# A change to a kernel

A Trainium2 kernel in raw Bass. Each change is traced through the code before it is run; then its result is given, and at the end why.

## The inputs

From the reference program:

~~~python
kernel_name = 'mk_flamingo_gated_d2_seqx_r2_3e72f8'
~~~

The reference program's inputs, by name, type and shape:

~~~text
x: float32 [2, 2048, 512]
ctx_1024: float32 [2, 154, 512]
mask_BxSxS2_ik0: int32 [2, 2048, 154]
g_xattn: float32 [2]
g_ffn: float32 [2]
L0_xattn_wq_w: float32 [512, 512]
L0_xattn_wk_w: float32 [512, 512]
L0_xattn_wv_w: float32 [512, 512]
L0_xattn_dense_w: float32 [512, 512]
L0_xattn_wq_b: float32 [512]
L0_xattn_wk_b: float32 [512]
L0_xattn_wv_b: float32 [512]
L0_xattn_dense_b: float32 [512]
L0_ffn_W1: float32 [512, 2048]
L0_ffn_b1: float32 [2048]
L0_ffn_W2: float32 [2048, 512]
L0_ffn_b2: float32 [512]
L1_xattn_Wq: float32 [512, 512]
L1_xattn_bq: float32 [512]
L1_xattn_Wk: float32 [512, 512]
L1_xattn_bk: float32 [512]
L1_xattn_Wv: float32 [512, 512]
L1_xattn_bv: float32 [512]
L1_xattn_qn_scale: float32 [512]
L1_xattn_qn_bias: float32 [512]
L1_xattn_kn_scale: float32 [512]
L1_xattn_kn_bias: float32 [512]
L1_xattn_vn_scale: float32 [512]
L1_xattn_vn_bias: float32 [512]
L1_xattn_Wo: float32 [512, 512]
L1_xattn_bo: float32 [512]
L1_ffn_w1: float32 [512, 2048]
L1_ffn_b1: float32 [2048]
L1_ffn_w2: float32 [2048, 512]
L1_ffn_b2: float32 [512]
~~~

## The kernel

This version passes the check below. Parts that the changes do not touch are left out, as marked.

~~~python
import concourse.bass as bass
from concourse import mybir
from concourse.alu_op_type import AluOpType as ALU
from contextlib import ExitStack
from dataclasses import dataclass
import math
import numpy as np
DT = mybir.dt
F32, F32R, BF16, F16, I32 = DT.float32, DT.float32r, DT.bfloat16, DT.float16, DT.int32
ACT = mybir.ActivationFunctionType
AX = mybir.AxisListType
B, S, D = 2, 2048, 512
KEYS, HEADS, DH = 154, 16, 32
INNER = 2048
P = 128
KT = D // P
MT = INNER // P
GH = P // DH
CHUNK = 512
QT = CHUNK // P
CPB = S // CHUNK
NCH = B * CPB
TAIL = KEYS - P
SLOT = 32
KPAD = P + SLOT
BIG = float(2.0 ** 100)
LN_EPS, HEAD_LN_EPS = 1e-5, 1e-6
ROUND_256 = float(1.5 * 2 ** 15)
# ... lines 29 to 38 left out
KEYS_AT = 29 * T2
MIDDLE = 42 * T2
LATE = 67 * T2
LAST = 95 * T2
ODD = 103 * T2
def hi_lo_matmul(nc, out, lhs, rhs, first, last):
    passes = ((0, 0), (0, 1), (1, 0))
    for n, (a, b) in enumerate(passes):
        done = nc.tensor.matmul(out, lhs[a], rhs[b], start=first and n == 0,
# ... lines 48 to 57 left out
class Named:
    def __init__(self, nc, ctx, prefix):
        self.nc, self.ctx, self.prefix, self.sems = nc, ctx, prefix, []
        ctx.callback(self.end)
    def end(self):
        self.nc.clear_and_free_semaphores(self.sems)
        self.nc.all_engine_barrier()
    def sb(self, name, shape, dt=F32):
        return self.ctx.enter_context(self.nc.sbuf_tensor(f"{self.prefix}_{name}", shape, dt))
    def ps(self, name, shape, dt=F32):
        return self.ctx.enter_context(self.nc.psum_tensor(f"{self.prefix}_{name}", shape, dt))
    def sem(self, name):
        self.sems.append(self.nc.alloc_semaphore(f"{self.prefix}_{name}"))
        return self.sems[-1]
class Place:
    def __init__(self, nc, prefix):
        self.nc, self.prefix = nc, prefix
    def at(self, name, offset, shape, dt=F32):
        with ExitStack() as skip:
            if offset:
                skip.enter_context(self.nc.sbuf_tensor(f"{self.prefix}_{name}_skip", [P, offset // 4], F32))
            return skip.enter_context(self.nc.sbuf_tensor(f"{self.prefix}_{name}", shape, dt))
    def small(self, offset, group):
        room = [offset]
        def place(name, shape):
            tensor = self.at(f"{group}_{name}", room[0], shape)
            room[0] += -(-4 * math.prod(shape[1:]) // 32) * 32
# ... lines 85 to 104 stand in the diff
        self.nc, self.given = nc, given
        self.src = dict(ctx0=w["ctxT"][0], ctx1=w["ctxT"][1], wk=w["wk"], wv=w["wv"], wq=w["wq"], wd=w["wd"])
        base = dict(ctx=MIDDLE + 13 * T2, wk=KEYS_AT, wv=LAST, wq=0, wd=LAST)
        self.hi, self.lo, self.raw = ({x: place.at(f"{x}_{y}", o + T8 * i, [P, KT * D], dt)
                                       for x, o in base.items()}
                                      for i, y, dt in ((0, "hi", F32R), (1, "lo", F32R), (1, "raw", F32)))
        half = KT * D // 2
        self.parts = dict(ctx0=[(0, half)], ctx1=[(half, 2 * half)], wk=[(0, half), (half, 2 * half)],
                          wv=[(0, 2 * half)], wq=[(0, 2 * half)], wd=[(0, 2 * half)])
# ... lines 114 to 119 stand in the diff
        return self.hi[name], self.lo[name]
    def after(self, name, half=-1):
# ... lines 122 to 134 stand in the diff
        for i, (a, b) in enumerate(self.parts[name]):
# ... lines 136 to 142 stand in the diff
        at = place.at
        keys = Keys(at("k_hi", KEYS_AT, [P, B, KT, KPAD], F32R),
                    at("k_lo", KEYS_AT + 5120, [P, B, KT, KPAD], F32R),
                    at("k_bd", BD_AT, [P, B, KT, GH, KEYS], F32R),
                    at("k_tail", KEYS_AT + 10240, [P, B, KT, SLOT]),
                    at("v_main", KEYS_AT + 18432, [P, B, D]),
                    at("v_tail", KEYS_AT + 22528, [P, B, KT, P]))
        ctx_v, wk_s, wv_s, wq, wd = (front.pair(x) for x in ("ctx", "wk", "wv", "wq", "wd"))
        ctx_v = [x[:, :].rearrange("p (b k c) -> p b k c", b=B, k=KT) for x in ctx_v]
        k_nat = at("k_nat", MIDDLE + 21 * T2, [P, 2 * B, D])
        v_nat = at("v_nat", LATE + 6 * T8, [P, B, D])
        kv_rows = at("kv_rows", LATE + 6 * T8 + 2 * T2, [P, 2, D])
# ... lines 155 to 170 left out
        pick = at("pick", MIDDLE + T2, [P, 2 * KT, P], F32R)
# ... lines 172 to 182 left out
        gate_bias = at("gate_bias", LATE + 4 * T8 + 3 * T2, [P, D])
        xg = at("xg", LATE + 6 * T8, [P, QT, D])
        e_main = at("e_main", ODD, [P, KT, DH])
        e_tail = at("e_tail", ODD + 512, [P, DH])
# ... lines 187 to 199 left out
        out_bias = at("out_bias", KEYS_AT + 3 * T8, [P, D])
        if norm:
# ... lines 202 to 205 left out
            y_at = at("y_at", LATE + 4 * T8, [P, QT, D])
# ... lines 207 to 209 left out
        hold, gather = small("hold", [P, 1]), small("gather", [P, HEADS])
# ... lines 211 to 219 left out
        bank = [n.ps(f"bank{i}", [P, 512]) for i in range(2)]
        score = n.ps("score", [P, GH + 2, 512])
        values, sums = score[:, GH, :], score[:, GH + 1, :]
        hid, tr = bank, [values, sums]
        s_lo = front.s_lo
        k_rows_in, v_rows_in, v_norm_in = n.sem("k_rows_in"), n.sem("v_rows_in"), n.sem("v_norm_in")
        kv_zeroed, kv_ps, kv_bias = n.sem("kv_zeroed"), n.sem("kv_ps"), n.sem("kv_bias")
        kv_st, kv_agg, kv_eps, kv_rs = (n.sem(s) for s in ("kv_st", "kv_agg", "kv_eps", "kv_rs"))
# ... lines 228 to 233 stand in the diff
        gate_bias_done, pick_done = n.sem("gate_bias_done"), n.sem("pick_done")
        x_stats, x_mv, x_eps, x_rstd, x_norm = (n.sem(s) for s in
                                                ("x_stats", "x_mv", "x_eps", "x_rstd", "x_norm"))
        xT_ps, xT_hi, xT_lo = n.sem("xT_ps"), n.sem("xT_hi"), n.sem("xT_lo")
        q_ps, q_hi, q_lo = n.sem("q_ps"), n.sem("q_hi"), n.sem("q_lo")
        q_row, q_st, q_agg, q_eps, q_rs, q_norm = (n.sem(s) for s in
                                                   ("q_row", "q_st", "q_agg", "q_eps", "q_rs", "q_norm"))
        qT_ps, q_filled = n.sem("qT_ps"), n.sem("q_filled")
        maskT_in_sem = [n.sem(f"maskT_in{i}") for i in range(2)]
        mask_done, maskT_done = n.sem("mask_done"), n.sem("maskT_done")
        seeded = n.sem("seeded")
        tail_v_ps, tail_v_dve, tail_v_act = (n.sem(s) for s in ("tail_v_ps", "tail_v_dve", "tail_v_act"))
        dve_seeded, act_seeded = n.sem("dve_seeded"), n.sem("act_seeded")
        max_ps, max_done, neg_ps, neg_done = (n.sem(s) for s in
                                              ("max_ps", "max_done", "neg_ps", "neg_done"))
        score_ps, exp_done = n.sem("score_ps"), n.sem("exp_done")
        c_ps, c_out, p_used, s_out = n.sem("c_ps"), n.sem("c_out"), n.sem("p_used"), n.sem("s_out")
        sT_ps, recip_done, widened, rT_ps, c_normed = (n.sem(s) for s in (
            "sT_ps", "recip_done", "widened", "rT_ps", "c_normed"))
        cT_hi, cT_lo = n.sem("cT_hi"), n.sem("cT_lo")
        y_ps, y_done, xg_done, stored = (n.sem(s) for s in ("y_ps", "y_done", "xg_done", "stored"))
        WB = 4
        w1_in, w2_in = ([n.sem(f"{x}_in{i}") for i in range(WB)] for x in ("w1", "w2"))
        w_hi, w_lo, w_lo_late = n.sem("w_hi"), n.sem("w_lo"), n.sem("w_lo_late")
        bias_in, bias_done = n.sem("bias_in"), n.sem("bias_done")
        h_ps, h_full, h_hi, h_lo = (n.sem(s) for s in ("h_ps", "h_full", "h_hi", "h_lo"))
        gridded, ends, slope, dist, lerp, added, rounded = (n.sem(s) for s in (
# ... lines 261 to 269 stand in the diff
        made = 1 if given else 0
        qT_of = lambda it: qT1 if norm or it % 2 else qT0
        src_v, mid_v, dst_v = (x.rearrange("(c q p) n -> c p q n", q=QT, p=P) for x in (src, mid, dst))
        w1_v = w["w1"].rearrange("(k p) (m c) -> m p k c", p=P, c=P)
        w2_v = w["w2"].rearrange("(m p) n -> m p n", p=P)
        n_consts = 128 if norm else 112
# ... lines 276 to 280 left out
        max_banks = lambda it, m: score[:, 2 * pair_of(it, m):2 * pair_of(it, m) + 2, 0:2 * KEYS]
# ... lines 282 to 292 left out
        def _(sp):
            def load(i):
                if i:
                    sp.wait_ge(xT_ps, KT * i)
                if i == last and given:
                    sp.wait_ge(front.stored, 16)
# ... lines 299 to 303 left out
                sp.dma_start(x_in[:, :, :], chunk).then_inc(x_loaded, 16)
# ... lines 305 to 309 left out
            def load_maskT(it):
                for i in range(2):
                    if it:
                        sp.wait_ge(maskT_done, 2 * it - 1 + i)
                    sp.dma_start(maskT_in[:, i, :], w["maskT"][it, i]).then_inc(maskT_in_sem[i], 16)
            def load_residual(i):
# ... lines 316 to 319 left out
                sp.dma_start(xg[:, :, :], src_v[i] if i < NCH else mid_v[i - NCH]).then_inc(xg_loaded, 16)
            def load_last_residual():
                sp.wait_ge(xT_ps, KT * (NCH + 1))
                sp.dma_start(x_in[:, :, :], src_v[last]).then_inc(last_loaded, 16)
            def store(i):
                if i < NCH:
                    sp.wait_ge(y_done, QT * i + QT)
                    sp.dma_start(mid_v[i], (x_in if i == last else xg)[:, :, :]).then_inc(stored, 16)
                else:
                    sp.wait_ge(yf_done, QT * (i - NCH) + QT)
                    final = ahead is not None and i == 2 * NCH - 1
                    sp.dma_start(dst_v[i - NCH], xg[:, :, :]).then_inc(ahead.stored if final else stored, 16)
# ... lines 332 to 343 left out
                    sp.wait_ge(w_hi, 2 * (m - WB) + 2)
                sp.dma_start(tw_raw[m][:, 1, :], w2_v[m]).then_inc(w2_in[m % WB], 16)
            if not given:
# ... lines 347 to 358 stand in the diff
            sp.dma_start(pick_raw[:, :, :], w["pick"]).then_inc(consts_in, 16)
            sp.dma_start(e_main[:, :, :], w["e_main"]).then_inc(consts_in, 16)
            sp.dma_start(e_tail[:, :], w["e_tail"]).then_inc(consts_in, 16)
            sp.dma_start(gather[:, :], w["gather"]).then_inc(consts_in, 16)
            sp.dma_start(gate_bias[:, :], w["bd_rows"]).then_inc(consts_in, 16)
            sp.dma_start(q_col[:, :, :], w["q_col"]).then_inc(consts_in, 16)
            sp.dma_start(b1[:, :], w["b1"]).then_inc(consts_in, 16)
            if norm:
                sp.dma_start(q_rows[:, :], w["bq_rows"]).then_inc(consts_in, 16)
# ... lines 368 to 377 left out
            for it in range(NCH):
# ... lines 379 to 388 left out
                if it == last:
                    for m in range(2, 2 + WB):
                        weights(m)
                    sp.dma_start(out_bias[:, :], w["b2_rows"]).then_inc(bias_in, 16)
# ... lines 393 to 401 left out
            for i in range(NCH, 2 * NCH):
                if i + 2 < 2 * NCH or (ahead and i + 2 == 2 * NCH):
                    load(i + 2)
                if ahead and i == 2 * NCH - 1:
                    for name, done in (("wq", 2), ("wk", 4), ("ctx0", 10), ("ctx1", 10)):
                        sp.wait_ge(h_used, MT * last + done)
                        ahead.load(sp, name)
                if ahead or i + 1 < 2 * NCH:
                    store(i)
                if i + 1 < 2 * NCH:
# ... lines 412 to 419 stand in the diff
        @block.gpsimd
        def _(pool):
            nc.gpsimd.memset(minus_half[:, :], -0.5).then_inc(zeroed, 1)
# ... lines 423 to 427 left out
            if norm:
# ... lines 429 to 431 left out
                nc.gpsimd.memset(grid_bias[:, 3:4], ROUND_256).then_inc(zeroed, 1)
                nc.gpsimd.memset(grid_bias[:, 4:5], -ROUND_256).then_inc(zeroed, 1)
# ... lines 434 to 439 left out
            def rstd_of(it, mv_done, eps_done, done, m, r, e):
                pool.wait_ge(mv_done, QT * it + QT)
                nc.gpsimd.tensor_tensor(r[:, :], m[:, :, 1], e, ALU.add).then_inc(eps_done, 1)
                pool.wait_ge(eps_done, it + 1)
                nc.gpsimd.tensor_tensor(r[:, :], r[:, :], minus_half[:, :], ALU.pow)\
                    .then_inc(done, 1)
# ... lines 446 to 449 left out
            def add_bias(i, rows):
# ... lines 451 to 455 left out
                nc.gpsimd.tensor_tensor(to[:, :, :], to[:, :, :],
                                        rows[:, :].unsqueeze(1).broadcast_to([P, QT, D]),
                                        ALU.add).then_inc(xg_done, 1)
# ... lines 459 to 467 left out
            def weights_lo(m):
                for i in range(2):
                    pool.wait_ge(w_hi, 2 * m + i + 1)
                    nc.gpsimd.tensor_tensor(tw_lo[m][:, i, :], tw_raw[m][:, i, :],
                                            tw_hi[m][:, i, :].bitcast(F32), ALU.subtract)\
                        .then_inc(w_lo, 1)
            def kv_rstd_of(u):
                pool.wait_ge(kv_agg, u + 1)
                nc.gpsimd.tensor_scalar(kv_rstd[:, u:u + 1], kv_mv[:, u, 1:2], HEAD_LN_EPS, None,
                                        ALU.add).then_inc(kv_eps, 1)
                pool.wait_ge(kv_eps, u + 1)
                nc.gpsimd.tensor_tensor(kv_rstd[:, u:u + 1], kv_rstd[:, u:u + 1], minus_half[:, 0:1],
                                        ALU.pow).then_inc(kv_rs, 1)
            if not given:
                x_rstd_of(0)
# ... lines 483 to 496 stand in the diff
                    widen(it - 1, range(RB))
                    add_bias(it - 1, gate_bias)
                    if norm:
                        widen(it - 1, range(RB, KT))
                if it == last:
                    add_bias(last, gate_bias)
# ... lines 503 to 525 left out
        def _(act):
            def pick_front():
                act.wait_ge(consts_in, n_consts)
# ... lines 529 to 532 left out
            def k_out_of(b):
                if norm:
                    act.wait_ge(k_col_done, 1)
                for t in range(KT):
                    act.wait_ge(kT_ps, b * KT + t // 2 * 2 + 2)
                    src = kT_bank(b, t)[:, (t % 2) * 256:(t % 2) * 256 + KPAD]
# ... lines 539 to 545 left out
            def k_hi_of(b):
                act.wait_ge(k_out, KT * b + KT)
                nc.scalar.activation(keys.hi[:, b, :, :], k_all[:, b, :, :], ACT.Copy).then_inc(k_hi, 1)
            def k_bd_of(b, js):
# ... lines 550 to 554 left out
                for j in js:
                    nc.scalar.activation(keys.bd[own_rows[j], b, :, j, :], k_all[own_rows[j], b, :, 0:KEYS],
                                         ACT.Copy).then_inc(bd_done, 1)
# ... lines 558 to 587 left out
            def q_front(it, ts):
                for t in ts:
                    q_fill(it, t)
                    q_hi_of(it, t)
# ... lines 592 to 616 left out
            def exps_main(it, t):
                if KT * it + t >= 2:
                    act.wait_ge(p_used, KT * it + t - 1)
                for j in range(GH):
                    act.wait_ge(score_ps, NS * it + KT + GH * t + j + 1)
                    nc.scalar.activation(p_main[:, t % 2, j, :], score[:, j, :], ACT.Exp)\
                        .then_inc(exp_done, 1)
# ... lines 624 to 633 left out
            def s_evict(it):
# ... lines 635 to 639 left out
                nc.scalar.activation(s_sb[:, :], sums[:, :], ACT.Copy).then_inc(s_out, 1)
            def cT_back(it, ts):
                if norm and it + 2 < NCH:
                    act.wait_ge(q_ps, KT * (it + 2) + KT)
                for t in ts:
                    act.wait_ge(c_normed, KT * it + t + 1)
# ... lines 646 to 699 left out
            if not norm:
                q_front(0, (2,))
            k_bd_of(0, (2, 3))
            if not norm:
                q_front(0, (3,))
            k_hi_of(0)
            if norm:
                act.wait_ge(zeroed, n_zero)
# ... lines 708 to 713 stand in the diff
                xT_front(it + 1, (0, 1))
                neg_front(it)
                xT_front(it + 1, (2, 3))
                exps_tail(it)
# ... lines 718 to 721 left out
                if not norm:
                    if more:
                        q_front(it + 1, (0,))
# ... lines 725 to 728 left out
                    if more:
                        q_front(it + 1, (1,))
                    else:
                        relu_hi(1)
                exps_main(it, 0)
                if norm:
                    seed_main(it, 1)
                if more and not norm:
                    q_front(it + 1, (2,))
                exps_main(it, 1)
# ... lines 739 to 747 stand in the diff
                if it and norm:
                    cT_back(it - 1, (0, 1))
                exps_main(it, 3)
                if it and not norm:
                    cT_back(it - 1, (0, 1))
                elif not it:
                    front.round_hi(act, "wd")
                if norm:
                    c_evict(it, 2)
                if more and norm:
                    q_front(it + 1, (0,))
# ... lines 759 to 799 left out
            for f in range(1, NCH):
                for m in range(MT):
# ... lines 802 to 812 left out
                        rounded_hi(u - 1)
                    if ahead and f == last and m in (8, 10, 15):
                        for name in {8: ("wq",), 10: ("wk",), 15: ("ctx0", "ctx1")}[m]:
# ... lines 816 to 822 stand in the diff
                    act.wait_ge(y_up, q + 1)
                    nc.scalar.activation(y_at[:, q, :], y_at[:, q, :], ACT.Identity,
                                         bias=grid_bias[:, 4:5]).then_inc(y_round, 1)
        @block.vector
        def _(dve):
            def norm_stats(it):
                dve.wait_ge(x_loaded, 16 * (it - made) + 16)
                for q in range(QT):
                    nc.vector.bn_stats(stats[:, q, :], x_in[:, q, :]).then_inc(x_stats, 1)
# ... lines 832 to 841 left out
            def mask_front(it):
# ... lines 843 to 845 left out
                nc.vector.tensor_scalar(mask_add[:, :, :], mask_in[:, :, :], 0, -BIG,
                                        ALU.is_equal, ALU.mult).then_inc(mask_done, 1)
            def maskT_front(it):
                for i, to in enumerate((mask_tail[:, :], mask_main[:, it % 2, :])):
# ... lines 850 to 855 left out
                    nc.vector.tensor_scalar(to, maskT_in[:, i, :], 0, -BIG, ALU.is_equal,
                                            ALU.mult).then_inc(maskT_done, 1)
            def seed_main(it, t):
                dve.wait_ge(maskT_done, 2 * it + 2)
                for j in range(GH - 1):
                    dve.wait_ge(exp_done, NS * it + GH * t + j + 1)
                    nc.vector.tensor_copy(score[:, j, :], mask_main[:, it % 2, :]).then_inc(dve_seeded, 1)
# ... lines 863 to 869 left out
            def q_low(it, ts):
                for t in ts:
                    hi, lo = qT_of(it)
                    dve.wait_ge(q_hi, KT * it + t + 1)
                    nc.vector.tensor_tensor(lo[:, t, :], q32[t][:, :], hi[:, t, :].bitcast(F32),
                                            ALU.subtract).then_inc(q_lo, 1)
# ... lines 876 to 899 left out
            def tail_values_out(it, t):
                dve.wait_ge(tail_v_ps, 3 * it + t)
                if it >= 2:
                    dve.wait_ge(cT_lo, KT * (it - 2) + t + 1)
                nc.vector.tensor_copy(c_sb[:, it % 2, t, :], score[:, t, :]).then_inc(tail_v_dve, 1)
            def c_add(it, t):
# ... lines 906 to 911 left out
                nc.vector.tensor_tensor(c, values, c, ALU.add).then_inc(c_out, 1)
            def c_back(it, ts):
                for t in ts:
                    u = KT * it + t
                    c = c_sb[:, it % 2, t, :]
                    if not norm:
                        dve.wait_ge(c_out, u + 1)
                    dve.wait_ge(rT_ps, u + 1)
                    nc.vector.tensor_tensor(c, c, bank[t % 2][:, :], ALU.mult).then_inc(c_normed, 1)
                    if t != ts[0]:
                        lo_of(it, t - 1)
                lo_of(it, ts[-1])
# ... lines 924 to 929 stand in the diff
                for t in ts:
                    lo_of(it, t)
            def lo_of(it, t):
                dve.wait_ge(cT_hi, KT * it + t + 1)
                nc.vector.tensor_tensor(cT[1][:, t, :], c_sb[:, it % 2, t, :],
                                        cT[0][:, t, :].bitcast(F32), ALU.subtract).then_inc(cT_lo, 1)
            def recip_of(it):
                dve.wait_ge(sT_ps, it + 1)
                s = sums[:, 0:QT * HEADS].rearrange("p (q t j) -> p q t j", q=QT, t=KT)
                nc.vector.reciprocal(rs[:, :, :, :].rearrange("p t q j -> p q t j"), s)\
                    .then_inc(recip_done, 1)
# ... lines 941 to 946 stand in the diff
            def weights_lo_late(m):
                for i in range(2):
                    dve.wait_ge(w_hi, 2 * m + i + 1)
                    nc.vector.tensor_tensor(tw_lo[m][:, i, :], tw_raw[m][:, i, :],
                                            tw_hi[m][:, i, :].bitcast(F32), ALU.subtract)\
                        .then_inc(w_lo_late, 1)
            def relu_lo(u):
                dve.wait_ge(h_hi, u + 1)
                nc.vector.tensor_tensor(h[1][u % HB][:, :], full[u % 2][:, :],
                                        h[0][u % HB][:, :].bitcast(F32), ALU.subtract)\
# ... lines 957 to 964 left out
            def gelu_parts(u):
# ... lines 966 to 971 left out
                nc.vector.tensor_tensor(at_next[s][:, :], at_next[s][:, :], at_grid[u % AB][:, :],
                                        ALU.subtract).then_inc(slope, 1)
# ... lines 974 to 987 left out
            def rounded_lo(u):
                dve.wait_ge(h_hi, u + 1)
                nc.vector.scalar_tensor_tensor(h[1][u % HB][:, :], at_grid[u % AB][:, :], -ROUND_256,
                                               h[0][u % HB][:, :].bitcast(F32), ALU.add,
                                               ALU.subtract).then_inc(h_lo, 1)
            def y_plain(f):
# ... lines 994 to 996 left out
                for q in range(QT):
                    if f == last:
                        dve.wait_ge(h_row, q + 1)
                    nc.vector.scalar_tensor_tensor(xg[:, q, :], score[:, q, :], gate_f, xg[:, q, :],
                                                   ALU.mult, ALU.add).then_inc(yf_done, 1)
            def y_add_bias(f):
                dve.wait_ge(bias_in, 16)
                dve.wait_ge(h_used, MT * f + MT)
                if f:
                    dve.wait_ge(yf_done, QT * f)
                for q in range(QT):
                    nc.vector.tensor_tensor(y_at[:, q, :], score[:, q, :], out_bias[:, :], ALU.add)\
                        .then_inc(y_bias, 1)
            def y_rounded(f, q):
                dve.wait_ge(y_bias, QT * f + q + 1)
                nc.vector.tensor_scalar(y_at[:, q, :], y_at[:, q, :], ROUND_256, ROUND_256, ALU.add,
                                        ALU.subtract).then_inc(y_round, 1)
                dve.wait_ge(y_round, QT * f + q + 1)
# ... lines 1015 to 1067 left out
            dve.wait_ge(consts_in, n_consts)
# ... lines 1069 to 1104 left out
            for it in range(last):
# ... lines 1106 to 1112 left out
                if norm:
# ... lines 1114 to 1118 left out
                    if it:
                        c_mult(it - 1, (0, 1))
# ... lines 1121 to 1123 left out
                    q_norm_stats(it + 1)
                    seed_main(it, 3)
                    q_norm_apply(it + 1)
                else:
# ... lines 1128 to 1141 stand in the diff
                    c_add(it, 2)
# ... lines 1143 to 1153 stand in the diff
                        q_low(it + 1, (m // 3,))
                    if it and m in (7, 11, 14):
                        y_back(it - 1, (m - 6) // 4)
                if it:
                    y_back(it - 1, 3)
                else:
# ... lines 1160 to 1162 left out
                    front.take_lo(dve, "wd")
# ... lines 1164 to 1204 left out
            for u in range(2, MT * NCH):
# ... lines 1206 to 1237 left out
                if f < last or ahead:
# ... lines 1239 to 1242 left out
                if ahead and f == last and m in (8, 11, 15):
                    for name in {8: ("wq",), 11: ("wk",), 15: ("ctx0", "ctx1")}[m]:
                        ahead.take_lo(dve, name)
            if norm:
                dve.wait_ge(xg_loaded, 16 * (NCH + last))
                gelu_parts(MT * NCH - 1)
# ... lines 1249 to 1264 stand in the diff
        def _(pe):
            q_free = q_filled
            def xT_front(i, ks):
# ... lines 1268 to 1273 stand in the diff
                    elif i == NCH + 1:
                        if k:
                            pe.wait_ge(recip_done, NCH)
                        else:
                            pe.wait_ge(c_out, KT * NCH)
# ... lines 1279 to 1286 left out
                    for q in range(QT):
                        done = nc.tensor.transpose(to[k % 2][:, q * P:(q + 1) * P],
                                                   x_in[:, q, k * P:(k + 1) * P], ident[:, :])
                    done.then_inc(xT_ps, 1)
            def kv_part(u, k):
                b, side = u % 4 // 2, u % 2
                if u == 0 and k in (0, 2):
                    pe.wait_ge(s_lo, max(front.after("wk", k // 2), front.after("ctx0")))
                elif u in (2, 4) and k == 0:
                    pe.wait_ge(s_lo, front.after("ctx1" if u == 2 else "wv"))
# ... lines 1297 to 1302 left out
                done = hi_lo_matmul(nc, kv_bank(u), lhs, rhs, k == 0, k == KT - 1)
                if k == KT - 1:
                    done.then_inc(kv_ps, 1)
            def kT_front(b):
# ... lines 1307 to 1309 left out
                for t in range(KT):
                    to, at = kT_bank(b, t), (t % 2) * 256
                    nc.tensor.transpose(to[:, at:at + P], k_nat[:, 2 * b, t * P:(t + 1) * P], ident[:, :])
                    nc.tensor.transpose(to[:, at + P:at + KPAD],
                                        k_nat[0:SLOT, 2 * b + 1, t * P:(t + 1) * P],
                                        ident[0:SLOT, 0:SLOT]).then_inc(kT_ps, 1)
            def q_front(it, ts):
                if it == 0:
                    pe.wait_ge(s_lo, front.after("wq"))
                pe.wait_ge(xT_lo, KT * it + KT)
                for t in ts:
                    if t >= 2:
                        pe.wait_ge(q_row if norm else q_filled, KT * it + t - 1)
                        if norm and it >= 2:
                            pe.wait_ge(c_normed, KT * (it - 2) + t - 1)
                    for k in range(KT):
                        if norm:
                            lhs = [x[:, k, t * P:(t + 1) * P] for x in xT]
                            rhs = [x[:, k * D:(k + 1) * D] for x in wq]
                        else:
                            lhs = [x[:, k * D + t * P:k * D + (t + 1) * P] for x in wq]
                            rhs = [x[:, k, :] for x in xT]
                        done = hi_lo_matmul(nc, bank[t % 2][:, :], lhs, rhs, k == 0, k == KT - 1)
                    done.then_inc(q_ps, 1)
            def qT_front(it, ts):
                pe.wait_ge(q_norm, QT * it + QT)
                for t in ts:
                    if t >= 2:
                        pe.wait_ge(q_filled, KT * it + t - 1)
                    elif it >= 2:
                        pe.wait_ge(c_normed, KT * (it - 2) + t + 3)
                    for q in range(QT):
                        done = nc.tensor.transpose(bank[t % 2][:, q * P:(q + 1) * P],
                                                   qn[:, q, t * P:(t + 1) * P], ident[:, :])
                    done.then_inc(qT_ps, 1)
            def max_of(it, m):
# ... lines 1346 to 1361 left out
                for a in range(2):
# ... lines 1363 to 1366 left out
                    done = nc.tensor.matmul(to, qT_of(it)[0][:, t, q * P:(q + 1) * P],
# ... lines 1368 to 1370 left out
            def neg_front(it):
# ... lines 1372 to 1376 left out
                for q in range(QT):
                    done = nc.tensor.transpose(sums[:, q * P:(q + 1) * P], maxes[:, q, :], ident[:, :])
# ... lines 1379 to 1401 left out
            def scores_main(it, t):
                b = it // CPB
                rows = [slice(DH * j, DH * (j + 1)) for j in range(GH)]
# ... lines 1405 to 1427 left out
            def tail_values(it):
# ... lines 1429 to 1436 left out
                for t in range(KT):
                    for j in range(GH):
                        c = own_rows[group_of(t, j)]
                        to = score[own_rows[j], t, :] if t else values[own_rows[j], :]
                        done = nc.tensor.matmul(to, keys.v_tail[c, b, t, own_rows[j]], p_tail[c, t, :],
                                                start=True, stop=t > 0, skip_group_check=True)
                    if t:
                        done.then_inc(tail_v_ps, 1)
            def values_of(it, t):
                b = it // CPB
                pe.wait_ge(exp_done, NS * it + KT + GH * (t + 1))
                if KT * it + t:
                    pe.wait_ge(c_out, KT * it + t)
                else:
                    pe.wait_ge(kv_bias, 8)
                if norm:
                    if t == 0 and it % CPB == 0:
                        pe.wait_ge(v_placed, V_COPIES * (b + 1))
                    for j in range(GH):
                        own = slice(DH * j, DH * (j + 1))
                        nc.tensor.matmul(values[own, :], keys.v_tail[:, b, t, own], p_tail[:, t, :],
                                         start=True, stop=False, skip_group_check=True)
                for j in range(GH):
                    head = GH * t + j
                    done = nc.tensor.matmul(values[DH * j:DH * (j + 1), :],
                                            keys.v_main[:, b, DH * head:DH * (head + 1)],
                                            p_main[:, t % 2, j, :], start=t > 0 and not norm, stop=True,
                                            skip_group_check=True)
                done.then_inc(c_ps, 1)
                if t == 0 and it:
                    pe.wait_ge(recip_done, it)
                for j in range(GH):
                    done = nc.tensor.matmul(sums[DH * j:DH * (j + 1), :], e_main[:, t, :],
                                            p_main[:, t % 2, j, :], start=t == 0,
                                            stop=t == KT - 1, skip_group_check=True)
                if t == 0:
                    for g in range(KT):
                        done = nc.tensor.matmul(sums[DH * g:DH * (g + 1), :], e_tail[:, :],
                                                p_tail[:, g, :], start=False, stop=False,
                                                skip_group_check=True)
                done.then_inc(p_used, 1)
            def sums_front(it):
# ... lines 1479 to 1481 left out
                for q in range(QT):
                    done = nc.tensor.matmul(sums[:, q * HEADS:(q + 1) * HEADS],
                                            s_sb[:, q * P:(q + 1) * P], gather[:, :],
                                            start=True, stop=True)
                done.then_inc(sT_ps, 1)
            def recips(it, ts):
                for t in ts:
# ... lines 1489 to 1497 left out
                    else:
                        pe.wait_ge(c_normed, KT * it + t - 1)
                    for q in range(QT):
                        done = nc.tensor.transpose(bank[t % 2][:, q * P:(q + 1) * P],
                                                   r_wide[:, t % RB, q, :],
                                                   ident[:, :])
# ... lines 1504 to 1511 stand in the diff
                    pe.wait_ge(y_done, QT * it + q - 1)
                elif k == 0 and norm and it + 2 < NCH:
                    pe.wait_ge(q_filled, KT * (it + 2) + q + 3)
                done = hi_lo_matmul(nc, bank[q % 2][:, :], [x[:, k, q * P:(q + 1) * P] for x in cT],
                                    [x[:, k * D:(k + 1) * D] for x in wd], k == 0, k == KT - 1)
                if k == KT - 1:
                    done.then_inc(y_ps, 1)
            def first_product(u):
# ... lines 1520 to 1531 left out
                for k in range(KT):
                    if m == 0 and f:
                        pe.wait_ge(xT_lo, KT * (NCH + f) + k + 1)
                    done = hi_lo_matmul(nc, hid[u % 2][:, :],
                                        [x[m][:, 0, k * P:(k + 1) * P] for x in (tw_hi, tw_lo)],
                                        [x[:, k, :] for x in xTf], k == 0, k == KT - 1)
                done.then_inc(h_ps, 1)
            def second_product(u):
# ... lines 1540 to 1543 left out
                for q in range(QT):
                    if m == 0 and f:
                        pe.wait_ge(y_bias if norm else yf_done, QT * (f - 1) + q + 1)
                    done = hi_lo_matmul(nc, score[:, q, :],
                                        [x[u % HB][:, q * P:(q + 1) * P] for x in h],
                                        [x[m][:, 1, :] for x in (tw_hi, tw_lo)], m == 0, m == MT - 1)
                    if u == MT * NCH - 1:
                        done.then_inc(h_row, 1)
                if u < MT * NCH - 1:
                    done.then_inc(h_used, 1)
# ... lines 1554 to 1577 left out
            for it in range(NCH):
                more = it < last
# ... lines 1580 to 1595 left out
                if more:
                    q_front(it + 1, (1,))
                else:
                    first_product(1)
                if not norm:
                    scores_main(it, 0)
                    if more:
                        q_front(it + 1, (2,))
                scores_main(it, 1)
# ... lines 1605 to 1617 stand in the diff
                if more and norm:
                    qT_front(it + 1, (0, 1))
                    values_of(it, 3)
                if it and not norm:
                    recips(it - 1, (2, 3))
                if more:
# ... lines 1624 to 1660 left out
            second_product(MT * NCH - 1)
def flamingo_kernel(nc, d, out):
    with ExitStack() as ctx:
        sb = lambda name, shape, dt=F32: ctx.enter_context(nc.sbuf_tensor(name, shape, dt))
# ... lines 1665 to 1683 stand in the diff
def kernel(**inputs):
    import concourse.bacc as bacc
    from concourse.bass_utils import run_bass_kernel_spmd
    a = {k: np.asarray(v) for k, v in inputs.items()}
    rows = lambda v: np.ascontiguousarray(np.broadcast_to(v, (P, v.shape[0])))
    cols = lambda v: np.ascontiguousarray(v.reshape(-1, P).T)
    f32 = a["x"].dtype
    d = {"x": a["x"].reshape(B * S, D), "ident": np.eye(P, dtype=f32)}
    d["gates"] = rows(np.concatenate([a["g_xattn"], a["g_ffn"]]))
    c = a["ctx_1024"].transpose(0, 2, 1)
    ctxT = np.zeros((B, D, 2 * P), f32)
# ... lines 1695 to 1701 left out
    maskT = np.zeros((NCH, 2, P, CHUNK), m.dtype)
# ... lines 1703 to 1706 left out
    pick = np.zeros((P, 2 * KT, P), f32)
    e_main = np.zeros((P, KT, DH), f32)
    e_tail = np.zeros((P, DH), f32)
    gather = np.zeros((P, HEADS), f32)
# ... lines 1711 to 1722 left out
    for layer, names in enumerate((("wq_w", "wk_w", "wv_w", "dense_w", "wq_b", "wk_b", "wv_b", "dense_b"),
                                   ("Wq", "Wk", "Wv", "Wo", "bq", "bk", "bv", "bo"))):
        wq, wk, wv, wd, bq, bk, bv, bd = (a[f"L{layer}_xattn_{x}"] for x in names)
        if layer == 0:
            wq, wk, wv, wd = (np.ascontiguousarray(x.T) for x in (wq, wk, wv, wd))
# ... lines 1728 to 1749 left out
~~~

## The check

Each version is built for the chip and then run in the instruction-level simulator with its race detector on. The run must end, and the outputs must be finite and agree with the reference within bounds. A version can fail by a data race, a semaphore race, a deadlock, NaN or inf, wrong values, a read of memory that it has not written, or a refusal by the build. The simulator fills memory that was never written with NaN and refuses most reads of bytes that still belong to an earlier tile.

## Change 1, to the kernel above

~~~diff
--- before.py
+++ after.py
@@ -85,20 +85,6 @@
             assert room[0] <= KEYS_AT
             return tensor
         return place
-def constants_phase(nc, ident, ident_bf, gates, ident_dram, gates_dram):
-    with ExitStack() as ctx:
-        n = Named(nc, ctx, "const")
-        loaded, cast = n.sem("loaded"), n.sem("cast")
-        block = ctx.enter_context(nc.Block())
-        @block.sync
-        def _(sp):
-            sp.dma_start(ident[:, :], ident_dram).then_inc(loaded, 16)
-            sp.dma_start(gates[:, :], gates_dram).then_inc(loaded, 16)
-        @block.scalar
-        def _(act):
-            act.wait_ge(loaded, 32)
-            nc.scalar.activation(gates[:, :], gates[:, :], ACT.Tanh).then_inc(cast, 1)
-            nc.scalar.activation(ident_bf[:, :], ident[:, :], ACT.Copy).then_inc(cast, 1)
 class Front:
     def __init__(self, nc, ctx, pre, w, given):
         n, place = Named(nc, ctx, pre + "front"), Place(nc, pre + "front")
@@ -114,6 +100,7 @@
         self.order = ("wq", "wk", "ctx0", "ctx1", "wv", "wd") if given else \
             ("ctx0", "wk", "ctx1", "wv", "wq", "wd")
         self.loaded = {x: n.sem(f"{x}_in") for x in self.order}
+        self.wk_second = None if given else n.sem("wk_second_in")
         self.s_hi, self.s_lo = n.sem("s_hi"), n.sem("s_lo")
         self.stored = n.sem("stored")
     def pair(self, name):
@@ -122,13 +109,21 @@
         ahead = sum(len(self.parts[x]) for x in self.order[:self.order.index(name)])
         return ahead + (len(self.parts[name]) if half < 0 else half + 1)
     def load(self, sp, name):
+        if name == "wk" and not self.given:
+            for (a, b), done, rows in zip(self.parts[name], (self.loaded[name], self.wk_second),
+                                          (self.src[name][0:D // 2], self.src[name][D // 2:D])):
+                sp.dma_start(self.raw[name][:, a:b].rearrange("p (k c) -> p k c", k=KT // 2),
+                             rows.rearrange("(k p) c -> p k c", p=P)).then_inc(done, 16)
+            return
         (a, _), (_, b) = self.parts[name][0], self.parts[name][-1]
         sp.dma_start(self.raw[name.rstrip("01")][:, a:b].rearrange("p (k c) -> p k c", k=KT),
                      self.src[name].rearrange("(k p) c -> p k c", p=P)).then_inc(self.loaded[name], 16)
     def round_hi(self, act, name):
         x = name.rstrip("01")
         act.wait_ge(self.loaded[name], 16)
-        for a, b in self.parts[name]:
+        for i, (a, b) in enumerate(self.parts[name]):
+            if i and name == "wk" and not self.given:
+                act.wait_ge(self.wk_second, 16)
             self.nc.scalar.activation(self.hi[x][:, a:b], self.raw[x][:, a:b], ACT.Copy).then_inc(self.s_hi, 1)
     def take_lo(self, dve, name):
         x = name.rstrip("01")
@@ -136,7 +131,7 @@
             dve.wait_ge(self.s_hi, self.after(name, i))
             self.nc.vector.tensor_tensor(self.lo[x][:, a:b], self.raw[x][:, a:b],
                                          self.hi[x][:, a:b].bitcast(F32), ALU.subtract).then_inc(self.s_lo, 1)
-def layer_phase(nc, pre, w, ident, ident_bf, gate, gate_f, norm, place, x_in, front, ahead, src,
+def layer_phase(nc, pre, w, ident, ident_bf, gates, gate, gate_f, norm, place, x_in, front, ahead, src,
                 mid, dst):
     with ExitStack() as ctx:
         n = Named(nc, ctx, pre + "lay")
@@ -228,6 +223,7 @@
         k_col_done, k_norm, kT_ps, k_out = (n.sem(s) for s in ("k_col_done", "k_norm", "kT_ps", "k_out"))
         k_hi, bd_done, k_lo = n.sem("k_hi"), n.sem("bd_done"), n.sem("k_lo")
         v_scaled, v_ready, v_placed = n.sem("v_scaled"), n.sem("v_ready"), n.sem("v_placed")
+        ident_in, gates_in, gates_ready = n.sem("ident_in"), n.sem("gates_in"), n.sem("gates_ready")
         consts_in, x_loaded, mask_loaded = n.sem("consts_in"), n.sem("x_loaded"), n.sem("mask_loaded")
         xg_loaded, last_loaded = n.sem("xg_loaded"), n.sem("last_loaded")
         zeroed, ones_set = n.sem("zeroed"), n.sem("ones_set")
@@ -261,9 +257,11 @@
             "gridded", "ends", "slope", "dist", "lerp", "added", "rounded"))
         h_used, h_row, y_up = n.sem("h_used"), n.sem("h_row"), n.sem("y_up")
         row_out = [n.sem(f"row_out{q}") for q in range(QT)]
+        last_rounded = n.sem("last_rounded")
         y_bias, y_round, yf_done = n.sem("y_bias"), n.sem("y_round"), n.sem("yf_done")
         block = ctx.enter_context(nc.Block())
         NS = HEADS + KT
+        LAST_ROWS = (0, 3, 1, 2)
         NM = KT * QT
         last = NCH - 1
         given = front.given
@@ -347,12 +345,15 @@
                 front.load(sp, "ctx0")
                 front.load(sp, "wk")
                 front.load(sp, "ctx1")
+                sp.dma_start(ident[:, :], w["ident"]).then_inc(ident_in, 16)
                 load(0)
             sp.dma_start(kv_rows[:, 0, :], w["bk_rows"]).then_inc(k_rows_in, 16)
             front.load(sp, "wv")
             if not given:
                 front.load(sp, "wq")
             sp.dma_start(kv_rows[:, 1, :], w["bv_rows"]).then_inc(v_rows_in, 16)
+            if not given:
+                sp.dma_start(gates[:, :], w["gates"]).then_inc(gates_in, 16)
             if norm:
                 sp.dma_start(k_col[:, 0, :], w["k_scale"]).then_inc(k_rows_in, 16)
                 sp.dma_start(k_col[:, 1, :], w["k_bias"]).then_inc(k_rows_in, 16)
@@ -412,8 +413,8 @@
                     load_residual(i + 1)
             sp.wait_ge(stored, 16 * (2 * NCH - 1))
             if not ahead:
-                for q in range(QT):
-                    sp.wait_ge(yf_done, QT * last + q + 1)
+                for n_done, q in enumerate(LAST_ROWS):
+                    sp.wait_ge(yf_done, QT * last + n_done + 1)
                     sp.dma_start(dst_v[last][:, q, :], xg[:, q, :]).then_inc(row_out[q], 16)
                 for q in range(QT):
                     sp.wait_ge(row_out[q], 16)
@@ -483,14 +484,16 @@
             if norm:
                 for u in range(4):
                     kv_rstd_of(u)
-            pool.wait_ge(consts_in, n_consts)
-            nc.gpsimd.tensor_scalar(gate_bias[:, :], gate_bias[:, :], gate, None, ALU.mult)\
-                .then_inc(gate_bias_done, 1)
             x_rstd_of(1)
             if norm:
                 q_rstd_of(0)
                 for u in range(4, 8):
                     kv_rstd_of(u)
+            pool.wait_ge(consts_in, n_consts)
+            if not given:
+                pool.wait_ge(gates_ready, 1)
+            nc.gpsimd.tensor_scalar(gate_bias[:, :], gate_bias[:, :], gate, None, ALU.mult)\
+                .then_inc(gate_bias_done, 1)
             pool.wait_ge(gate_bias_done, 1)
             for it in range(NCH):
                 if it:
@@ -708,6 +711,11 @@
                 q_front(0, range(KT))
             k_hi_of(1)
             k_bd_of(1, range(GH))
+            if not given:
+                act.wait_ge(ident_in, 16)
+                nc.scalar.activation(ident_bf[:, :], ident[:, :], ACT.Copy)
+                act.wait_ge(gates_in, 16)
+                nc.scalar.activation(gates[:, :], gates[:, :], ACT.Tanh).then_inc(gates_ready, 1)
             act.wait_ge(pick_done, 2)
             for it in range(NCH):
                 more = it < last
@@ -739,9 +747,9 @@
                 if norm:
                     seed_main(it, 2)
                 c_evict(it, 0)
+                exps_main(it, 2)
                 if more and not norm:
                     q_front(it + 1, (3,))
-                exps_main(it, 2)
                 if norm:
                     seed_main(it, 3)
                     c_evict(it, 1)
@@ -816,7 +824,7 @@
                             ahead.round_hi(act, name)
             if norm:
                 rounded_hi(MT * NCH - 1)
-                for q in range(QT):
+                for q in range(QT - 1):
                     act.wait_ge(y_bias, QT * last + q + 1)
                     nc.scalar.activation(y_at[:, q, :], y_at[:, q, :], ACT.Identity,
                                          bias=grid_bias[:, 3:4]).then_inc(y_up, 1)
@@ -924,6 +932,8 @@
             def c_mult(it, ts):
                 for t in ts:
                     c = c_sb[:, it % 2, t, :]
+                    if not norm:
+                        dve.wait_ge(c_out, KT * it + t + 1)
                     dve.wait_ge(rT_ps, KT * it + t + 1)
                     nc.vector.tensor_tensor(c, c, bank[t % 2][:, :], ALU.mult).then_inc(c_normed, 1)
             def c_low(it, ts):
@@ -941,6 +951,8 @@
             def y_back(it, q):
                 if q == 0:
                     dve.wait_ge(xg_done, it + 1)
+                    if it == 0 and not given:
+                        dve.wait_ge(gates_ready, 1)
                 dve.wait_ge(y_ps, QT * it + q + 1)
                 to = (x_in if it == last else xg)[:, q, :]
                 nc.vector.scalar_tensor_tensor(to, bank[q % 2][:, :], gate, to, ALU.mult, ALU.add).then_inc(y_done, 1)
@@ -1128,14 +1140,15 @@
                     tail_values_out(it, 1)
                     q_low(it + 1, (0, 1))
                     norm_stats(it + 2)
-                    q_low(it + 1, (2, 3))
+                    q_low(it + 1, (2,))
                     norm_apply(it + 2)
+                    q_low(it + 1, (3,))
                     c_add(it, 1)
                 if it and norm:
                     c_mult(it - 1, (2, 3))
                     c_low(it - 1, (0, 1))
                 elif it:
-                    c_back(it - 1, (0, 1))
+                    c_mult(it - 1, (0, 1))
                 if norm:
                     norm_apply(it + 2)
                 else:
@@ -1143,11 +1156,14 @@
                 if it and norm:
                     c_low(it - 1, (2, 3))
                 elif it:
-                    c_back(it - 1, (2, 3))
+                    c_mult(it - 1, (2, 3))
+                    c_low(it - 1, (0, 1))
                 if norm:
                     q_low(it + 1, (0, 1))
                 for m in range(NM):
                     max_of(it + 1, m)
+                    if m < 2 and it and not norm:
+                        c_low(it - 1, (m + 2,))
                     if m == 2 and not norm:
                         c_add(it, 3)
                     if m in (6, 9) and norm:
@@ -1249,16 +1265,20 @@
                 rounded_lo(MT * NCH - 2)
                 gelu_sum(MT * NCH - 1)
                 rounded_lo(MT * NCH - 1)
-                for q in range(QT + 1):
-                    if q < QT:
-                        dve.wait_ge(h_row, q + 1)
-                        nc.vector.tensor_tensor(y_at[:, q, :], score[:, q, :], out_bias[:, :], ALU.add)\
-                            .then_inc(y_bias, 1)
-                    if q:
-                        dve.wait_ge(y_round, QT * last + q)
-                        nc.vector.scalar_tensor_tensor(xg[:, q - 1, :], y_at[:, q - 1, :], gate_f,
-                                                       xg[:, q - 1, :], ALU.mult, ALU.add)\
-                            .then_inc(yf_done, 1)
+                for q in range(QT):
+                    dve.wait_ge(h_row, q + 1)
+                    nc.vector.tensor_tensor(y_at[:, q, :], score[:, q, :], out_bias[:, :], ALU.add)\
+                        .then_inc(y_bias, 1)
+                dve.wait_ge(y_bias, QT * NCH)
+                nc.vector.tensor_scalar(y_at[:, QT - 1, :], y_at[:, QT - 1, :], ROUND_256, ROUND_256,
+                                        ALU.add, ALU.subtract).then_inc(last_rounded, 1)
+                for q in LAST_ROWS:
+                    if q == QT - 1:
+                        dve.wait_ge(last_rounded, 1)
+                    else:
+                        dve.wait_ge(y_round, QT * last + q + 1)
+                    nc.vector.scalar_tensor_tensor(xg[:, q, :], y_at[:, q, :], gate_f, xg[:, q, :],
+                                                   ALU.mult, ALU.add).then_inc(yf_done, 1)
             else:
                 y_plain(last)
         @block.tensor
@@ -1268,6 +1288,8 @@
                 if i >= made:
                     pe.wait_ge(x_norm, QT * (i - made) + QT)
                 to = bank if i <= NCH else tr
+                if i == 0 and not given:
+                    pe.wait_ge(ident_in, 16)
                 for k in ks:
                     if k >= 2:
                         pe.wait_ge(xT_lo, KT * i + k - 1)
@@ -1504,8 +1526,9 @@
                     done.then_inc(rT_ps, 1)
             def y_back(it, i):
                 q, k = i // KT, i % KT
+                if i < KT:
+                    pe.wait_ge(cT_lo, KT * it + i + 1)
                 if i == 0:
-                    pe.wait_ge(cT_lo, KT * it + KT)
                     if it == 0:
                         pe.wait_ge(s_lo, front.after("wd"))
                 if k == 0 and q >= 2:
@@ -1605,13 +1628,18 @@
                 if norm and it:
                     recips(it - 1, (0, 1))
                 values_of(it, 0)
-                if more:
-                    q_front(it + 1, (2, 3) if norm else (3,))
+                if more and norm:
+                    q_front(it + 1, (2, 3))
                 scores_main(it, 2)
-                values_of(it, 1)
+                if more and not norm:
+                    q_front(it + 1, (3,))
+                else:
+                    values_of(it, 1)
                 if norm and it:
                     recips(it - 1, (2, 3))
                 scores_main(it, 3)
+                if more and not norm:
+                    values_of(it, 1)
                 if it and not norm:
                     recips(it - 1, (0, 1))
                 values_of(it, 2)
@@ -1665,19 +1693,18 @@
         ident, ident_bf = sb("ident", [P, P]), sb("ident_bf", [P, P], BF16)
         gates = sb("gates", [P, 4])
         streams = [nc.dram_tensor(f"stream{i}", [B * S, D], F32).ap() for i in range(3)]
-        constants_phase(nc, ident, ident_bf, gates, d["ident"], d["gates"])
         x_in = Place(nc, "both").at("x_in", LATE + 5 * T8, [P, QT, D])
         ws, fronts = [], []
         for layer in range(2):
             pre = f"l{layer}_"
             w = {k[3:]: v for k, v in d.items() if k.startswith(pre)}
-            ws.append(w | {k: d[k] for k in ("ctxT", "pick", "e_main", "e_tail", "gather", "mask", "maskT")})
+            ws.append(w | {k: d[k] for k in ("ctxT", "pick", "e_main", "e_tail", "gather", "mask", "maskT", "ident", "gates")})
             fronts.append(Front(nc, ctx, pre, ws[layer], given=layer == 1))
         stream = d["x"]
         for layer in range(2):
             pre = f"l{layer}_"
             to = streams[2] if layer == 0 else out
-            layer_phase(nc, pre, ws[layer], ident, ident_bf, gates[:, layer:layer + 1],
+            layer_phase(nc, pre, ws[layer], ident, ident_bf, gates, gates[:, layer:layer + 1],
                         gates[:, 2 + layer:3 + layer], layer == 1, Place(nc, pre + "at"), x_in,
                         fronts[layer], None if layer else fronts[1], stream, streams[layer], to)
             stream = to
~~~

### Trace

1. Hunks in order.
- `constants_phase` goes (ident and gates loads, the ident_bf copy, Tanh, closing barrier).
- `Front` gains `wk_second`; `load`/`round_hi` split wk.
- `layer_phase` takes `gates`, adds `ident_in`, `gates_in`, `gates_ready`, `last_rounded`, `LAST_ROWS`.
- SP loads ident before x and gates after the bv rows; final stores follow `LAST_ROWS`.
- Pool moves the `gate_bias` multiply after the rstd work.
- ACT makes ident_bf and Tanh after `k_bd_of(1, ...)`; `exps_main(it, 2)` precedes q_front 3; the closing loop has 3 rows.
- DVE: `c_mult` gets a c_out wait, `y_back` a gates wait, layer 0 replaces `c_back` with c_mult/c_low, the last rows are reordered.
- PE: ident wait in `xT_front`, per-k cT_lo waits in `y_back`, values_of(1) and q_front 3 moved.

2. wk split. `half = KT * D // 2` is 1024, so the parts are (0,1024) and (1024,2048). Each DMA views its half as 2 x 512 and its source as rows 0..255 or 256..511. k = 0,1 land at 0 and 512, k = 2,3 at 1024 and 1536, as before. Could ACT read half two early? At i = 1 it waits `wk_second` at 16, and each semaphore has one DMA. The Trainium skill's DMA page says only the full 16 means all data landed. `self.given` is set in the constructor. Closed.

3. Gates. SP loads them with `gates_in`; ACT waits 16, applies Tanh and increments `gates_ready`. Who reads `gate`? Pool's `gate_bias` multiply now waits `gates_ready` 1. DVE `y_back(0, 0)` waits it too, and later y_back calls and `y_plain` follow on that queue. Layer 1 starts after the layer 0 `Named.end` barrier. The ACT waits need only two SP DMAs issued in the prelude, and the printed SP lines between them wait on nothing computed by ACT. No cycle; the readers are covered.

4. ident. `xT_front(0, ...)` waits `ident_in` 16 before its first transpose. `kT_front` also reads ident without its own wait. If xT_front(0) is earlier on PE, the wait covers both; the prelude order is in left-out lines 1554 to 1577. SP issues ident right after ctx1 and before x, while kT_front needs the kv projection and the k eviction, so the data would normally be early, although that is not an order. No printed line shows kT_front first.

5. ident_bf. `nc.scalar.activation(ident_bf[:, :], ident[:, :], ACT.Copy)` carries no increment. The next ACT instruction increments `gates_ready`, and the Trainium skill's ScalarE queue is strict FIFO, so a wait on a later ACT increment can follow it. Which PE line reads ident_bf? None is printed. Score matmuls that follow `neg_done` would be covered, since `neg_front(0)` stands after the copy on ACT. A maximum matmul that adds the mask before neg_front would need another order: PE max_of(0) depends on q_hi and bd of b=0, both earlier than the copy. Lines 1346 to 1361 and 1363 to 1366 decide and are left out. This stays the main exposure.

6. Pool order. `x_rstd_of(1)` now precedes the wait for `consts_in`. It reads the statistics of x, `eps` and `minus_half`, none from the constants. The widened add_bias still comes after `gate_bias_done`. No producer of `gates_ready` needs gate_bias first.

7. PE and ACT loop in layer 0, it = 1. PE: values_of(0), scores_main(2), q_front(2,(3,)), scores_main(3), values_of(1), recips(0,(0,1)), values_of(2). ACT: exps 1, c_evict 0, exps 2, q_front 3, exps 3. Exps 2 waits p_used >= 4+2-1 = 5, given by values_of(0). PE q_front t=3 waits q_filled >= 8+2 = 10, given by ACT fill t=1, issued earlier. scores_main(3) overwrites banks after exps 2, which stands ahead of q_front 3 on ACT. Exps 3 waits p_used >= 6 from values_of(1), and values_of(1) needs exps 1 and c_out >= 5 from c_evict 0. No circle. At it = 3, `more` is false: the else branch issues values_of(1) once and the second `if` does not repeat it. For norm with more, the else branch runs it once too.

8. DVE, it = 1. q_low 2, norm_apply(3), q_low 3, c_add 1: q_low 3 waits ACT q_front 3, which needs only PE q_front 3. c_mult(0,(0,1)) waits rT_ps 1 and 2, then c_add(1,2), then c_mult(0,(2,3)) with rT_ps 3 and 4. The printed recips wait for t=2 is c_normed >= 1, given already. c_low(0,(0,1)) waits cT_hi 1,2 from ACT cT_back after exps 3; exps 3 does not need c_low. Could the same bank be overwritten? recips t=2 reuses bank 0 only after c_normed of t=0. Closed.

9. Remaining low parts. c_low t=2 follows DVE max_of(2,0), t=3 follows max_of(2,1). PE `y_back` i=2 waits cT_lo 3 and i=3 waits 4. If PE interleaves y_back i beside max i, maxima 0 and 1 are already issued, so DVE can reach both. The interleave itself is left out. For i = 0..3, q = 0 and k = i, so the new waits cover each first cT[k] read; later q rows reuse covered data. At it = 3 the code outside DVE's `range(last)` retains its own path, and `c_back` still exists.

10. Final rows in layer 1. Earlier f give y_bias 12 and y_round 12. Four additions raise y_bias to 16, and the row 3 rounding waits `QT * NCH` = 16, which closes its in-place read. ACT rounds rows 0,1,2, giving y_round 13,14,15. DVE order 0,3,1,2 waits 13, last_rounded, 14, 15. SP waits yf_done 13,14,15,16 and stores 0,3,1,2 in that order; row_out is indexed by q. The two-operation rounding equals `y_rounded`. Values and counts agree.

11. Semaphore number: five names are added while two temporary ones go; the absolute total cannot be formed. Tensors are the same size, and the dict passed as `w` now includes ident and gates.

12. Weighing: the wk split, the gates, the reordering and the last rows close on printed waits. The riskiest access is the PE read of ident_bf, closed for any reader behind `neg_done` by ACT order; an earlier reader in the left-out maximum code would be a race in layer 0. The printed lines lead to a forecast of a pass.

Verdict before the run: it passes the check (chance of passing: 64 in 100).

### Result

The version failed with a data race.

~~~text
PsumBankConflict: PSUM bank conflict (core 0): PE WRITE(l0_lay_bank0) and the earlier DVE READ(l0_lay_bank0) both use PSUM bank 0, partitions 0-31, and nothing orders them: the earlier instruction is DVE instruction #447 and engine PE is only synchronized with DVE instructions through #446.
Prior Instruction I-3065 : DVE TensorTensor wait:S[l0_lay_rT_ps]>=27 out=[dt.float32@l0_at_c_sb_set+1024:[[4096, 128], [1, 512]]] in=[dt.float32@l0_at_c_sb_set+1024:[[4096, 128], [1, 512]], dt.float32@l0_lay_bank0_set:[[512, 128], [1, 512]]] op=AluOpType.mult  update:S[l0_lay_c_normed]++1
Current Instruction I-6815 :  PE Matmult wait:S[l0_lay_cT_lo]>=25 out=[dt.float32@l0_lay_bank0_set:[[512, 128], [1, 512]]] in=[dt.float32r@l0_front_wd_hi_set:[[2048, 128], [1, 512]], dt.float32r@l0_at_xT_hi_set:[[2048, 128], [1, 128]]] start_tensor_calc=True stop_tensor_calc=False tile_size=(128, 128) tile_position=(0, 0) 
~~~

## Trying a fix

The PE instruction waits cT_lo >= 25. In PE `y_back`, KT * it + i + 1 = 25 gives it = 6, i = 0: the first write of bank[0] for that chunk. The DVE instruction waits rT_ps >= 27, hence it = 6, t = 2: the multiply that reads the widened reciprocals from bank[0]. The old wait at i == 0, cT_lo >= 28, implied all four multiplies, since each low part follows its cT_hi and thus its c_normed. The change's per-k wait covers only low part 0. Inside DVE's `range(last)` both `c_mult` calls precede `c_low`, but chunk 6 is finished after that loop, in left-out lines, likely by the retained `c_back`, which takes low parts 0 and 1 before multiplies 2 and 3. The repair must order the bank write after the reads. A c_normed wait in PE `y_back` does so for every caller and keeps the per-k waits. Row q = 1 is covered by the wait at i = 3.

~~~diff
--- before.py
+++ after.py
@@ -1527,4 +1527,6 @@
             def y_back(it, i):
                 q, k = i // KT, i % KT
+                if i == 0:
+                    pe.wait_ge(c_normed, KT * it + KT)
                 if i < KT:
                     pe.wait_ge(cT_lo, KT * it + i + 1)
~~~

For chunk 6 the new wait is c_normed >= 28, behind multiplies 2 and 3, so both banks are free. It cannot add a deadlock: the original cT_lo >= 28 at the same place already required those multiplies. DVE alone makes the increments, in chunk order. The remaining risk is a second fault that this one hid, in the last chunk or in layer 1, whose reordered rows may not have been reached; their printed counts agree. Chance of passing: 80 in 100.

The patched version passed the check.

The pass confirms that ordering `y_back` after the multiplies cures the fault; the patched version was not run on a chip. It waits for multiply 3 as well, whose bank 1 the q = 0 products do not write, so `KT * it + 3` would order bank 0, and that overlap is given up. The per-k waits stay.

One detail of the cause needs correction, and one is a guess. "The first write of bank[0] for that chunk" is only the first by `y_back`, since `recips` writes it earlier. "Low parts 0 and 1 before multiplies 2 and 3" is a guess at left-out lines.

## Why change 1 failed

The deciding rule is that a TensorE write and a VectorE read in one PSUM bank and quadrant need an order between them. The Trainium skill's PSUM page states it. Before the change the full `cT_lo` count at `i == 0` gave that order, although it names only the `cT` operand. On a chip PE may overwrite the reciprocals before or during the read, or the run may raise `PSUM_COLLISION`.

The trace in hindsight. Step 9 went wrong. It says "the new waits cover each first cT[k] read" and tests only the operand, never the output bank. It then passes over the end with "`c_back` still exists", although that helper's printed body takes the low parts in the same call as their multiplies, unlike the `c_mult` and `c_low` order in `range(last)`.

Step 8 closed bank 0 for `recips` only and left out `y_back` as its next writer. Step 12 is false where it says that the reordering closes on printed waits, and it puts the main risk at `ident_bf` instead.

The trace also took the wrong chunk count. `NCH = B * CPB` is 2 * 4 = 8, so `last` is 7: `more` is false at `it` = 7, not at 3 as step 7 says, and step 9 puts the end of `range(last)` at 3 as well. In step 10, `y_bias` and `y_round` start the final rows at 28, the row 3 rounding waits for 32, the `y_round` waits are 29, 30 and 31, and the `yf_done` waits are 29 to 32. The order argued there is unchanged, and this miscount did not cause the failure.

Steps 4 and 5 raised exposures for ident and ident_bf. The patched version has the same lines and passed the simulator; nothing is shown for a chip.

To carry over. When a wait is split into smaller counts per k, list everything the old count implied, including earlier reads of the PSUM bank about to be written. Check the increment order in every helper that feeds the semaphore, the tail's included.
